# ReLU linear attention in chunks, then a block-quantised gated feed-forward layer

A Trainium2 kernel in raw Bass, and a series of changes to it. Each change is traced through the code, then its result is given.

Each sequence is walked in chunks of 128 tokens, and two chunks form a half whose V, Q and K projections are made ahead of use. PE runs the projections, scores, state products, transposes and feed-forward products into eight PSUM banks; ACT evacuates PSUM with copies, ReLU and SiLU, DVE does masks, states, normalisation and low parts, and Pool does scaling and quantised products. The feed-forward products of a chunk trail its attention by two to three steps, so one step mixes work of several chunks. Counting semaphores order the engines: each producer raises one per finished piece and consumers wait for counts, mostly computed from the chunk or half number. `Banks.take` records the last user of each PSUM bank and makes PE wait for that user's release before it writes there again.

## The inputs

The reference program's inputs, by name, type and shape:

~~~text
L0_attn_x: float32 [16, 512, 256]
L0_attn_Wq: float32 [256, 1024]
L0_attn_Wk: float32 [256, 1024]
L0_attn_Wv: float32 [256, 1024]
L0_attn_Wo: float32 [1024, 256]
L0_attn_bo: float32 [256]
L0_ffn_w_gate: float32 [704, 256]
L0_ffn_w_up: float32 [704, 256]
L0_ffn_w_down: float32 [256, 704]
~~~

## The kernel

This version passes the check below. Parts that the changes do not touch are left out, as marked.

~~~python
from contextlib import ExitStack
import concourse.bass as bass
from concourse import mybir
ALU = mybir.AluOpType
ACT = mybir.ActivationFunctionType
AX = mybir.AxisListType
F32 = mybir.dt.float32
F32R = mybir.dt.float32r
I32 = mybir.dt.int32
BF16 = mybir.dt.bfloat16
P = 128
HALF = 2
FP4_BLOCK = 16
QK_EPS = 0.001
LN_EPS = 1e-5
SCALE_FLOOR = 1e-12
SQUARE_SCALE = 2.0 ** 11 / 6.0 ** 0.5
SQUARE_SHIFT = 341.0 * 2.0 ** 14
TIE_DOWN = 1.0 - 2.0 ** -22
class Banks:
    def __init__(self, table):
        self.table = table
        self.last = {}
    def take(self, pe, key, seq, sem, value):
        k = self.table[key]
        if k in self.last:
            was, count, at = self.last[k]
            pe.wait_ge(was, count(at))
        self.last[k] = (sem, value, seq)
        return k
def in_turn(keys, banks):
    return {key: n % banks for n, key in enumerate(keys)}
def build_program(nc, x, Wq, Wk, Wv, Wo, bo, w_gate, w_up, w_down, out):
    SEQS, N, DIM = x.shape
    INNER = Wq.shape[1]
    FFN = w_gate.shape[0]
    DH = 64
    HEADS = INNER // DH
    PAIRS = HEADS // 2
    CHUNKS = N // P
    UNITS = CHUNKS // HALF
    ALL_CHUNKS = SEQS * CHUNKS
    ALL_HALVES = SEQS * UNITS
    KD = DIM // P
    KI = INNER // P
    KF = -(-FFN // P)
    FPAD = KF * P
    FH = FFN // 2
    VW = DH + 1
    XB, HB = DIM // FP4_BLOCK, FFN // FP4_BLOCK
    HALF_PAIRS = PAIRS // 2
    HALF_COLS = HALF_PAIRS * VW
    HQ_GROUPS = [(0, 4), (4, KF)]
# ... lines 54 to 56 left out
    with ExitStack() as ctx:
        def sb(name, shape, dt=F32):
            return ctx.enter_context(nc.sbuf_tensor(name, shape, dt))
        def sem(name):
            return ctx.enter_context(nc.semaphore(name))
        def sems(name, n):
            return [sem(f"{name}{k}") for k in range(n)]
# ... lines 64 to 110 left out
        banks_all = ctx.enter_context(nc.psum_tensor("bank", [P, 8, 512], F32))
# ... lines 112 to 135 left out
        crossed_done = sem("crossed_done")
        av_done, den_ready, attn_ready = sem("av_done"), sem("den_ready"), sem("attn_ready")
        kv_done, state_ready = sem("kv_done"), sem("state_ready")
        attn_turned, attnT_hi_ready, attnT_ready = sem("attn_turned"), sem("attnT_hi_ready"), sem("attnT_ready")
# ... lines 140 to 156 left out
        def side_by_side(name, c, n):
            k = bank_of[name, c, n]
            assert bank_of[name, c, n + 1] == k + 1
            return banks_all[:, k:k + 2, 0:HALF_COLS]
        def exists(n, count):
            return 0 <= n < count
        def run_steps(step):
# ... lines 164 to 169 left out
        for c in range(CHUNKS):
            odd, update = c % 2 == 1, c < CHUNKS - 1
            keys += [("none", "c", c)] * (c == 2) + [("late_kv", c, n) for n in range(2) if c]
            keys += [("x", c, 0)] * (not odd) + [("scores", c, n) for n in range(2 if update else 4)]
            keys += [("k", c, n) for n in range(2) if update] + [("xq", c, 0)]
            keys += [("v", c, n) for n in range(2)] + [("kv", c, n) for n in range(2) if update]
# ... lines 176 to 181 left out
        QK_ORDER = [0, 4, 2, 6, 1, 5, 3, 7]
# ... lines 183 to 191 left out
        def key_rows(pair, late):
            at = DH * ((pair >= PAIRS // 2) != late)
            return slice(at, at + DH)
        def query_rows(pair, late):
            at = DH * ((pair % 2 == 1) != late)
            return slice(at, at + DH)
        def probs_cols(pair, odd, late):
            at = 512 * odd + (2 * (pair % (PAIRS // 2)) + late) * DH
            return slice(at, at + DH)
        def early_cols(pair):
            at = pair % 2 * 3 * DH
            return slice(at, at + DH)
        def late_cols(pair):
            at = pair % 2 * 3 * DH + (1 + pair // (PAIRS // 2)) * DH
            return slice(at, at + DH)
        probs_banks = probs[:, 0:4 * 6 * DH].rearrange("p (n t) -> p n t", n=4)
        state_mid = probs[:, 1024:1024 + PAIRS * VW].rearrange("p (n e) -> p n e", e=VW)
        def key_order(pair):
            return slice(DH, 3 * DH) if pair >= PAIRS // 2 else slice(0, P)
        def key_cols(t, pair, late):
            at = t * P + DH * ((pair >= PAIRS // 2) != late)
            return slice(at, at + DH)
        ffn_jobs = [(which, j, 2 * DIM) for which in ("gate", "up") for j in range(KF // 2)]
        GATE_UP_JOBS = len(ffn_jobs)
        ffn_jobs += [("down", r, FFN) for r in range(KD)]
        JOBS_AT = {(0, "attend"): (0,), (0, "update"): (1,), (0, "end"): (2,), (1, "scores"): (3,),
                   (1, "project"): (4,), (1, "end"): (5,), (2, "update"): (6,), (2, "end"): (7,)}
        def jobs_at(g, place):
            return JOBS_AT.get((g, place), ())
        def first_turn_of(job):
            return job if job < GATE_UP_JOBS else GATE_UP_JOBS + (job - GATE_UP_JOBS) * len(HQ_GROUPS)
        w_scales = [h_scale[:], w_scale[:, 0, :], w_scale[:, 1, :], w_scale[:, 2, :]]
        w_stage = [hid[:], silu[:].rearrange("p h f -> p (h f)"), h_scaled[:]]
        W_BANKS = [("hq", 0, 0), ("hq", 0, 1), ("gate_up", 0, 2), ("xq", 1, 0), ("gate_up", 1, 0), ("gate_up", 1, 2),
# ... lines 226 to 241 left out
        def as_rows(t, k):
            return t.rearrange("p (k n) -> p k n", k=k)
        def flat_slots(t):
            return t.rearrange("p a t -> p (a t)")
# ... lines 246 to 255 left out
        def _(sp):
# ... lines 257 to 267 left out
            def load_attn_weight(n):
                sp.dma_start(attn_weights[n][0], rows[n]).then_inc(attn_w_loaded[n], 16)
# ... lines 270 to 297 left out
            def step(b, c):
                g, u = CHUNKS * b + c, UNITS * b + c // 2
                if c % 2 == 1 and exists(u + 2, ALL_HALVES):
                    load_x(u + 2, c // 2)
                if exists(g - 3, ALL_CHUNKS):
                    sp.wait_ge(out_ready, g - 2)
                    sp.dma_start(out_chunks[g - 3], out_sb[:, c % 2, :]).then_inc(out_stored[c % 2], 16)
            run_steps(step)
            for k in range(2):
                sp.wait_ge(out_stored[k], 16 * ALL_CHUNKS // 2)
        @block.tensor
        def _(pe):
# ... lines 310 to 315 left out
            def turn_x(b, c, u):
                pe.wait_ge(xn_ready, u + 1)
                k = banks.take(pe, ("x", c, 0), b, xT_ready, lambda b: 2 * (UNITS * b + c // 2 + 1) + 1 if c != "first" else 1)
                for kt in range(KD):
                    for t in range(HALF):
                        last = pe.transpose(turn[k][:, kt * HALF + t, :], xn[:, t, kt * P:(kt + 1) * P], ident[:])
                last.then_inc(xT_turned, 1)
            def project_v(b, c, u, t, first=0):
                for n in range(2):
                    pe.wait_ge(xT_hi_ready, 2 * u + n + 1)
                    cols = slice(n * 512, (n + 1) * 512)
                    k = banks.take(pe, ("v", c, first + n), b, v_ready,
                                   lambda b, n=n: 4 * (UNITS * b + c // 2 + 1) + 2 * t + n + 1 if c != "first"
                                   else 2 * t + n + 1)
                    dst = bank[k][:]
                    at = key_order(n * PAIRS // 2)
                    product(dst, lambda kt: xT_hi[:, kt, t, at], lambda kt: wv_hi[:, kt, cols], KD, first=True)
                    if c == "first" and not t:
                        pe.wait_ge(attn_w_ready, 2)
                    product(dst, lambda kt: xT_hi[:, kt, t, at], lambda kt: wv_lo[:, kt, cols], KD)
                    pe.wait_ge(xT_ready, 2 * u + n + 1)
                    product(dst, lambda kt: xT_lo[:, kt, t, at], lambda kt: wv_hi[:, kt, cols], KD, last=True
                            ).then_inc(v_projected, 1)
            def project_qk(b, c, u, n0, n1):
                pe.wait_ge(xT_ready, 2 * u + 2)
                for n in range(n0, n1):
                    k = banks.take(pe, ("qk", c, n), b, qk_relu,
                                   lambda b, n=n: PAIRS * (UNITS * b + c // 2 + 1) + n + 1 if c != "first" else n + 1)
                    for s in range(2):
                        at = slice((2 * QK_ORDER[n] + s) * P, (2 * QK_ORDER[n] + s + 1) * P)
                        dst = bank[k][:, s * HALF * P:(s + 1) * HALF * P]
                        to = key_order(max(2 * QK_ORDER[n] + s - PAIRS, 0))
                        product(dst, lambda kt: wqk_hi[:, kt, at], lambda kt: xT_hi[:, kt, :, to], KD, first=True)
                        product(dst, lambda kt: wqk_lo[:, kt, at], lambda kt: xT_hi[:, kt, :, to], KD)
                        last = product(dst, lambda kt: wqk_hi[:, kt, at], lambda kt: xT_lo[:, kt, :, to], KD, last=True)
                    last.then_inc(qk_projected, 1)
# ... lines 352 to 387 left out
                            for odd in range(2):
                                rows = slice(DH * odd, DH * odd + DH)
                                last = pe.matmul(bank[to[odd]][key_rows(pair, True), late_cols(pair)],
                                                 qkT[rows, PAIRS + pair, key_cols(t, pair, True)],
                                                 qkT[rows, pair, t * P + DH:(t + 1) * P], start=True, stop=True)
                    last.then_inc(scores_done, 2)
            def turn_k(b, c):
                t = c % 2
                for n in range(2):
                    k = banks.take(pe, ("k", c, n), b, k_ready, lambda b, n=n: 2 * ((CHUNKS - 1) * b + c) + n + 1)
                    for j in range(4):
                        last = pe.transpose(turn[k][:, j, :], qkT[:, PAIRS + 4 * n + j, t * P:(t + 1) * P], ident[:])
                    last.then_inc(k_turned, 1)
            def keys_by_values(c, kv, late):
                for j in range(HALF_PAIRS):
                    for n in range(2):
                        pair = j + HALF_PAIRS * n
                        rows = key_rows(pair, late)
                        for odd in range(2):
                            at = pair * P + DH * odd
                            last = pe.matmul(bank[kv[n]][DH * odd:DH * odd + DH, j * VW:(j + 1) * VW],
                                             k_tok[rows, at:at + DH], v1[c // 2][rows, c % 2, 2 * pair + odd, :],
                                             start=j == 0, stop=True, skip_group_check=True)
                return last
            def late_keys(b, c):
                kv = [banks.take(pe, ("late_kv", c, n), b, state_ready, lambda b: (CHUNKS - 1) * b + c)
                      for n in range(2)]
                keys_by_values(c - 1, kv, True).then_inc(kv_done, 1)
            def attend(b, c, g, u):
                pe.wait_ge(v_ready, 4 * (u + 1))
                v = v1[c // 2]
                def early_keys():
                    pe.wait_ge(k_ready, 2 * ((CHUNKS - 1) * b + c + 1))
                    kv = [banks.take(pe, ("kv", c, n), b, state_mid_ready, lambda b: (CHUNKS - 1) * b + c + 1)
                          for n in range(2)]
                    keys_by_values(c, kv, False).then_inc(kv_early_done, 1)
                if c == 0:
                    early_keys()
                to = [[banks.take(pe, ("av", c, 2 * half + odd), b, attn_ready,
                                  lambda b, half=half: 2 * (CHUNKS * b + c) + half + 1) for odd in range(2)]
                      for half in range(2)]
                def dst(pair, odd, late):
                    j = pair % HALF_PAIRS
                    return bank[to[pair // HALF_PAIRS][odd]][query_rows(pair, late), j * VW:(j + 1) * VW]
                def probs_by_values(pair, odd, late, first):
                    rows = key_rows(pair, late)
                    return pe.matmul(dst(pair, odd, late), probs[rows, probs_cols(pair, odd, late)],
                                     v[rows, c % 2, 2 * pair + odd, :], start=first and pair % HALF_PAIRS < 2,
                                     stop=False, skip_group_check=True)
                pe.wait_ge(probs_ready, 4 * g + 4)
                for first in (True, False):
                    if c and not first:
                        early_keys()
                    for half in range(2):
                        if not first:
                            pe.wait_ge(late_keys_done, 2 * ((CHUNKS - 1) * b + c) + half + 1)
                        for pair in range(HALF_PAIRS * half, HALF_PAIRS * (half + 1)):
                            for odd in range(2):
                                last = probs_by_values(pair, odd, first != (half != odd), first)
                        if first:
                            last.then_inc(late_keys_done, 1)
                for late in (False, True):
                    if not late and c == 0:
                        continue
                    if late:
                        pe.wait_ge(state_mid_ready, (CHUNKS - 1) * b + c + 1)
                    else:
                        pe.wait_ge(state_ready, (CHUNKS - 1) * b + c)
                    held = state_mid if late else state[:]
                    at = c % 2 * P + late * DH
                    for half in range(2):
                        for pair in range(HALF_PAIRS * half, HALF_PAIRS * (half + 1)):
                            for odd in range(2):
                                rows = slice(DH * odd, DH * odd + DH)
                                last = pe.matmul(dst(pair, odd, late), qkT[rows, pair, at:at + DH],
                                                 held[rows, pair, :], start=False, stop=late, skip_group_check=True)
                        if late:
                            last.then_inc(av_done, 1)
            def last_attend(b, c, g, u):
                pe.wait_ge(v_ready, 4 * (u + 1))
                pe.wait_ge(state_ready, (CHUNKS - 1) * (b + 1))
                v = v1[c // 2]
                to = [[banks.take(pe, ("av", c, 2 * half + odd), b, attn_ready,
                                  lambda b, half=half: 2 * (CHUNKS * b + c) + half + 1) for odd in range(2)]
                      for half in range(2)]
                def dst(pair, odd, late):
                    j = pair % HALF_PAIRS
                    return bank[to[pair // HALF_PAIRS][odd]][query_rows(pair, late), j * VW:(j + 1) * VW]
                for crossed in (True, False):
                    for j in range(HALF_PAIRS):
                        for odd in range(2):
                            pair = j + HALF_PAIRS * (crossed != (odd == 1))
                            rows = slice(DH * odd, DH * odd + DH)
                            for late in (False, True):
                                at = c % 2 * P + late * DH
                                last = pe.matmul(dst(pair, odd, late), qkT[rows, pair, at:at + DH],
                                                 state[rows, pair, :], start=j == 0, stop=False,
                                                 skip_group_check=True)
                    if crossed:
                        last.then_inc(crossed_done, 1)
                pe.wait_ge(probs_ready, 4 * g + 4)
                pe.wait_ge(crossed_done, b + 1)
                for j in range(0, HALF_PAIRS, 2):
                    for odd in range(2):
                        for pair in (j, j + 1, j + HALF_PAIRS, j + 1 + HALF_PAIRS):
                            rows = key_rows(pair, False)
                            pe.matmul(dst(pair, odd, False), probs_banks[rows, j + odd, early_cols(pair)],
                                      v[rows, c % 2, 2 * pair + odd, :],
                                      start=False, stop=False, skip_group_check=True)
                for half in range(2):
                    for j in range(0, HALF_PAIRS, 2):
                        for odd in range(2):
                            for pair in (HALF_PAIRS * half + j, HALF_PAIRS * half + j + 1):
                                last = pe.matmul(dst(pair, odd, True), probs_banks[:, j + odd, late_cols(pair)],
                                                 v[:, c % 2, 2 * pair + odd, :],
                                                 start=False, stop=True, skip_group_check=True)
                    last.then_inc(av_done, 1)
            def turn_attn(b, c, g, n):
                pe.wait_ge(attn_ready, 2 * (g + 1))
# ... lines 507 to 526 left out
            def gate_up(b, c, g, half):
                cols = slice(half * FH, (half + 1) * FH)
                pe.wait_ge(xqT_hi_ready, g + 1)
                for s, (w_hi, w_lo, done, used) in enumerate(((wg_hi, wg_lo, gate_done, silu_ready),
# ... lines 531 to 537 left out
                    product(dst, lambda kt: xqT_lo[:, kt, :], lambda kt: w_hi[:, kt, cols], KD, last=True
                            ).then_inc(done, 1)
            def turn_hq(b, c, g, n):
                pe.wait_ge(hq_ready, g + 1)
                k = banks.take(pe, ("hq", c, n), b, hqT_ready, lambda b: 2 * (CHUNKS * b + c - 3) + n + 1)
                k0, k1 = HQ_GROUPS[n]
                for kt in range(k0, k1):
                    last = pe.transpose(turn[k][:, kt - k0, :], hq[:, kt * P:(kt + 1) * P], ident[:])
                last.then_inc(hq_turned, 1)
# ... lines 547 to 549 left out
                pe.wait_ge(hqT_hi_ready, 2 * (g + 1))
                product(dst, lambda kt: hqT_hi[:, kt, :], lambda kt: wd_hi[:, kt, :], KF, first=True)
                product(dst, lambda kt: hqT_hi[:, kt, :], lambda kt: wd_lo[:, kt, :], KF)
                pe.wait_ge(hqT_ready, 2 * (g + 1))
                product(dst, lambda kt: hqT_lo[:, kt, :], lambda kt: wd_hi[:, kt, :], KF, last=True
                        ).then_inc(down_done, 1)
            pe.wait_ge(constants_ready, 6)
            turn_x(0, "first", 0)
            pe.wait_ge(wv_hi_ready, 2)
            for t in range(HALF):
                project_v(0, "first", 0, t, 2 * t)
            pe.wait_ge(attn_w_ready, 4)
            project_qk(0, "first", 0, 0, PAIRS)
            def turn_weights(jobs):
                for job in jobs:
                    pe.wait_ge(ffn_w_quantized, job + 1)
                    for m, (blocks, *_) in enumerate(ffn_turns(ffn_jobs[job])):
                        m += first_turn_of(job)
                        k = banks.take(pe, W_BANKS[m], 0, ffn_w_ready, lambda b, m=m: m + 1)
                        for col, place in blocks:
                            last = pe.transpose(turn[k][:, place, :], hq[:, col:col + P], ident[:])
                        last.then_inc(ffn_w_turned, 1)
            def step(b, c):
                g, u = CHUNKS * b + c, UNITS * b + c // 2
                now, gated, downed = exists(g, ALL_CHUNKS), exists(g - 2, ALL_CHUNKS), exists(g - 3, ALL_CHUNKS)
                following = exists(u + 1, ALL_HALVES)
                project = c % 2 == 1 and now and following
                last = now and not following
                if c % 2 == 0 and following:
                    turn_x(b, c, u + 1)
                if last:
                    turn_xq(b, c, g - 2)
                    for n in range(2):
                        turn_hq(b, c, g - 3, n)
                if now:
                    if c:
                        late_keys(b, c)
                    if c < CHUNKS - 1:
                        scores(b, c, g, u)
                        turn_k(b, c)
                    else:
                        last_scores(b, c, g, u)
                turn_weights(jobs_at(g, "scores"))
                if gated and not last:
                    turn_xq(b, c, g - 2)
                if last:
                    down(b, c, g - 3)
                if now:
                    if following:
                        project_v(b, c, u + 1, c % 2)
                    if c < CHUNKS - 1:
                        attend(b, c, g, u)
                    else:
                        last_attend(b, c, g, u)
                turn_weights(jobs_at(g, "attend"))
                turn_weights(jobs_at(g, "update"))
                if g in (2, 3):
                    pe.wait_ge(ffn_w_ready, first_turn_of(GATE_UP_JOBS if g == 2 else len(ffn_jobs)))
                for n in range(2):
                    if project:
                        project_qk(b, c, u + 1, 2 * n, 2 * n + 2)
                    if downed and (following or not gated):
                        turn_hq(b, c, g - 3, n)
                turn_weights(jobs_at(g, "project"))
                for n in range(2):
                    if gated:
                        gate_up(b, c, g - 2, n)
                    if now:
                        turn_attn(b, c, g, n)
                if downed and gated and not now:
                    for n in range(2):
                        turn_hq(b, c, g - 3, n)
                if project:
                    project_qk(b, c, u + 1, 4, PAIRS)
                if downed and not last:
                    down(b, c, g - 3)
                if now:
                    if g == 0:
                        pe.wait_ge(wo_w_ready, 2)
                    project_out(b, c, g)
                turn_weights(jobs_at(g, "end"))
            run_steps(step)
        @block.scalar
        def _(act):
            def flat(t):
                return t.rearrange("p j t -> p (j t)")
            def evacuate_v(c, u, t, par, first=0):
                for n in range(2):
                    act.wait_ge(v_projected, 4 * u + 2 * t + n + 1)
                    act.activation(v1[par][:, t, n * 8:n * 8 + 8, 0:DH],
                                   bank[bank_of["v", c, first + n]][:].rearrange("p (h e) -> p h e", e=DH),
                                   ACT.Copy).then_inc(v_ready, 1)
            def relu_qk(c, u, n):
                m = QK_ORDER[n]
                act.wait_ge(qk_projected, PAIRS * u + n + 1)
                act.activation(flat(qkT[:, 2 * m:2 * m + 2, :]), bank[bank_of["qk", c, n]][:], ACT.Relu
                               ).then_inc(qk_relu, 1)
# ... lines 647 to 669 left out
            def square_weights(job):
                act.wait_ge(ffn_w_step, 4 * job + 4)
                cols = ffn_jobs[job][2]
                act.activation(w_square[:, job % 2, 0:cols], w_stage[job % 3][:, 0:cols], ACT.Square,
                               scale=SQUARE_SCALE).then_inc(ffn_w_square, 1)
# ... lines 675 to 734 left out
            def step(b, c):
                g, u = CHUNKS * b + c, UNITS * b + c // 2
                now, normed = exists(g, ALL_CHUNKS), exists(g - 1, ALL_CHUNKS)
                gated, downed = exists(g - 2, ALL_CHUNKS), exists(g - 3, ALL_CHUNKS)
                following = exists(u + 1, ALL_HALVES)
                project = c % 2 == 1 and now and following
                if not now:
                    tail(b, c)
                    return
                last = not following
                def high_attn(n):
                    act.wait_ge(attn_turned, 2 * g + n + 1)
# ... lines 747 to 753 left out
                def high_xq():
                    act.wait_ge(xq_turned, g - 1)
                    act.activation(flat(xqT_hi[:]), flat(turn[bank_of["xq", c, 0]][:, 0:KD, :]),
                                   ACT.Copy).then_inc(xqT_hi_ready, 1)
                if c % 2 == 0 and following:
                    high_x(c, u + 1)
                if last:
                    high_xq()
                    for n in range(2):
                        high_hq(n)
                if now and c < CHUNKS - 1:
                    for n in range(2):
                        act.wait_ge(k_turned, 2 * ((CHUNKS - 1) * b + c) + n + 1)
                        act.activation(k_tok[:, n * 512:(n + 1) * 512], flat(turn[bank_of["k", c, n]][:]),
                                       ACT.Copy).then_inc(k_ready, 1)
                high_ffn_weights(jobs_at(g, "scores"))
                if g == 0:
                    square_weights(3)
                if gated and not last:
                    high_xq()
                if normed:
                    act.wait_ge(ln2_shift, g)
                    act.activation(xn2[:], x2[:, (c - 1) % CHUNKS, :], ACT.Identity, bias=shift2[:],
                                   scale=rstd2[:]).then_inc(xn2_ready, 1)
                if now and following:
                    evacuate_v(c, u + 1, c % 2, 1 - c // 2)
                if normed:
                    act.wait_ge(x_scaled_ready, g)
                    act.activation(x_square[:], x_scaled[:], ACT.Square, scale=SQUARE_SCALE
                                   ).then_inc(x_square_ready, 1)
                high_ffn_weights(jobs_at(g, "attend"))
                high_ffn_weights(jobs_at(g, "update"))
                if g == 1:
                    square_weights(5)
                for n in range(2):
                    if project:
                        relu_qk(c, u + 1, 2 * n)
                        relu_qk(c, u + 1, 2 * n + 1)
                    if downed and not last:
                        high_hq(n)
                    if g == 1 and n == 1:
                        square_weights(6)
                high_ffn_weights(jobs_at(g, "project"))
                if g == 2:
                    act.wait_ge(ffn_w_quantized, len(ffn_jobs))
                for half in range(2):
                    if gated:
                        act.wait_ge(gate_done, 2 * (g - 2) + half + 1)
                        if downed:
                            act.wait_ge(hid_ready, 2 * (g - 3) + half + 1)
                        act.activation(silu[:, half, :], bank[bank_of["gate_up", c, 2 * half]][:, 0:FH],
                                       ACT.Silu).then_inc(silu_ready, 1)
                    if now:
                        high_attn(half)
                if project:
                    for n in range(4, PAIRS):
                        relu_qk(c, u + 1, n)
                if g < 2:
                    square_weights(4 if g == 0 else 7)
                if gated:
                    act.wait_ge(h_scaled_ready, g - 1)
                    act.activation(h_square[:], h_scaled[:], ACT.Square, scale=SQUARE_SCALE
                                   ).then_inc(h_square_ready, 1)
                if c % 2 == 1 and now and exists(u + 2, ALL_HALVES):
                    normalize_x(u + 2, c // 2)
                high_ffn_weights(jobs_at(g, "end"))
            run_steps(step)
        @block.gpsimd
        def _(pool):
# ... lines 823 to 852 left out
            def add_bias(u, par):
                pool.wait_ge(x_loaded[par], 16 * (u // 2 + 1))
                if u >= 2:
                    pool.wait_ge(x2_ready, 2 * u - 2)
                pool.tensor_tensor(x_bias[par][:], x_in[par][:],
                                   bias_row[:].rearrange("p (a d) -> p a d", a=1).broadcast_to([P, HALF, DIM]),
                                   ALU.add).then_inc(x_bias_ready, 1)
            def blocks(t, n):
                return t.rearrange("p (n k) -> p n k", k=FP4_BLOCK)
            def each(t, n):
                return t.rearrange("p (n a) -> p n a", a=1).broadcast_to([P, n, FP4_BLOCK])
            def scale_h(n):
                pool.wait_ge(h_grid_ready, n + 1)
                pool.tensor_tensor(blocks(hq[:, 0:FFN], HB), blocks(h_scaled[:], HB), each(h_scale[:], HB),
                                   ALU.mult).then_inc(hq_ready, 1)
            def scale_weights(jobs):
                for job in jobs:
                    cols = ffn_jobs[job][2]
                    nb = cols // FP4_BLOCK
                    pool.wait_ge(ffn_w_grid, 2 * job + 2)
                    if job:
                        pool.wait_ge(ffn_w_turned, first_turn_of(job))
                    pool.tensor_tensor(blocks(hq[:, 0:cols], nb), blocks(w_stage[job % 3][:, 0:cols], nb),
                                       each(w_scales[job % 4][:, 0:nb], nb), ALU.mult).then_inc(ffn_w_quantized, 1)
            def add_eps(u, n):
                at = qkT[:, 2 * QK_ORDER[n]:2 * QK_ORDER[n] + 2, :].rearrange("p j t -> p (j t)")
                pool.wait_ge(qk_relu, PAIRS * u + n + 1)
                pool.tensor_scalar(at, at, QK_EPS, 1.0, ALU.add, ALU.mult).then_inc(qk_ready, 1)
            rstd_1(0)
            rstd_1(1)
            for n in range(5):
                add_eps(0, n)
            scale_weights((0,))
            for n in range(5, PAIRS):
                add_eps(0, n)
            pool.wait_ge(bias_loaded, 16)
            add_bias(0, 0)
            def step(b, c):
                g, u = CHUNKS * b + c, UNITS * b + c // 2
                project = c % 2 == 1 and exists(g, ALL_CHUNKS) and exists(u + 1, ALL_HALVES)
                if g == 0:
                    scale_weights((1, 2))
                if exists(g - 1, ALL_CHUNKS):
                    pool.wait_ge(ln2_var, g)
                    pool.tensor_tensor(rstd2[:], var2[:], minus_half[:, 0:1], ALU.pow).then_inc(ln2_rstd, 1)
                    pool.wait_ge(ln2_rstd, g)
                    pool.tensor_tensor(shift2[:], minus_mean2[:], rstd2[:], ALU.mult).then_inc(ln2_shift, 1)
                    if g == 1:
                        scale_weights((4,))
                    pool.wait_ge(x_grid_ready, g)
                    if g >= 2:
                        pool.wait_ge(xq_turned, g - 1)
                    pool.tensor_tensor(blocks(xq[:], XB), blocks(x_scaled[:], XB), each(x_scale[:], XB),
                                       ALU.mult).then_inc(xq_ready, 1)
                    if g == 2:
                        scale_weights((7,))
                if c % 2 == 0 and exists(u + 1, ALL_HALVES):
                    add_bias(u + 1, 1 - c // 2)
                if c % 2 == 1 and exists(g - 3, ALL_CHUNKS) and g < ALL_CHUNKS - 2:
                    scale_h(g - 3)
                if g == 0:
                    scale_weights((3,))
                if project:
                    for n in range(4):
                        add_eps(u + 1, n)
                    if g == 1:
                        scale_weights((5,))
                    for n in range(4, 6):
                        add_eps(u + 1, n)
                if c % 2 == 1 and exists(u + 2, ALL_HALVES) and exists(g, ALL_CHUNKS):
                    rstd_1(u + 2)
                if project:
                    for n in range(6, PAIRS):
                        add_eps(u + 1, n)
                if g == 1:
                    scale_weights((6,))
                if exists(g - 2, ALL_CHUNKS) and (c % 2 == 1 or g >= ALL_CHUNKS - 2):
                    if g >= ALL_CHUNKS:
                        pool.wait_ge(hq_turned, 2 * (g - 2))
                    scale_h(g - 2)
            run_steps(step)
        @block.vector
        def _(dve):
            def flat(t):
                return t.rearrange("p j t -> p (j t)")
            def blocks(t):
                return t.rearrange("p (n k) -> p n k", k=FP4_BLOCK)
            def each(t, n, width):
                return t.rearrange("p (n a) -> p n a", a=1).broadcast_to([P, n, width])
            def low(dst, src, hi, sem, value, done):
                dve.wait_ge(sem, value)
                dve.tensor_tensor(dst, src, hi.bitcast(F32), ALU.subtract).then_inc(done, 1)
# ... lines 945 to 1048 left out
            def step(b, c):
                g, u = CHUNKS * b + c, UNITS * b + c // 2
                now, normed = exists(g, ALL_CHUNKS), exists(g - 1, ALL_CHUNKS)
                gated, downed = exists(g - 2, ALL_CHUNKS), exists(g - 3, ALL_CHUNKS)
                par = c // 2
                def is_step(n):
                    return g == n
# ... lines 1056 to 1069 left out
                def low_attn(n):
                    low(flat(attnT_lo[:, 4 * n:4 * n + 4, :]), flat(turn[bank_of["attn", c, n]][:]),
                        flat(attnT_hi[:, 4 * n:4 * n + 4, :]), attnT_hi_ready, 2 * g + n + 1, attnT_ready)
# ... lines 1073 to 1076 left out
                def add_early():
                    got = side_by_side("kv", c, 0)
                    held, mid = (t.rearrange("p (n j) e -> p n (j e)", n=2) for t in (state[:], state_mid))
                    dve.wait_ge(kv_early_done, (CHUNKS - 1) * b + c + 1)
                    if c == 0:
                        dve.tensor_copy(mid, got).then_inc(state_mid_ready, 1)
                    else:
                        dve.tensor_tensor(mid, held, got, ALU.add).then_inc(state_mid_ready, 1)
                def add_late():
# ... lines 1086 to 1089 left out
                    dve.tensor_tensor(held, mid, got, ALU.add).then_inc(state_ready, 1)
                def round_h(n):
                    round_end(h_scaled[:], h_square[:], h_square_ready, h_round, h_grid_ready, n)
                def normalize(half):
                    got = side_by_side("av", c, 2 * half).rearrange("p o (j e) -> p o j e", e=VW)
                    inv = inv_den[:, 8 * half:8 * half + 8].rearrange("p (o j a) -> p o j a", o=2, a=1)
                    to = attn[:, half * 512:(half + 1) * 512].rearrange("p (j o e) -> p o j e", o=2, e=DH)
                    dve.wait_ge(av_done, 2 * g + half + 1)
                    dve.reciprocal(inv, got[:, :, :, DH:VW]).then_inc(den_ready, 1)
                    dve.wait_ge(den_ready, 2 * g + half + 1)
                    dve.tensor_tensor(to, got[:, :, :, 0:DH], inv.broadcast_to([P, 2, HALF_PAIRS, DH]),
                                      ALU.mult).then_inc(attn_ready, 1)
                following = exists(u + 1, ALL_HALVES)
                last = now and not following
                norm = c % 2 == 1 and now and exists(u + 2, ALL_HALVES)
                def low_xq():
                    low(flat(xqT_lo[:]), flat(turn[bank_of["xq", c, 0]][:, 0:KD, :]), flat(xqT_hi[:]),
                        xqT_hi_ready, g - 1, xqT_ready)
# ... lines 1108 to 1116 left out
                def end_x():
                    round_end(x_scaled[:], x_square[:], x_square_ready, x_round, x_grid_ready, g - 1)
# ... lines 1119 to 1128 left out
                def residual():
                    dve.wait_ge(down_done, g - 2)
                    if g >= 5:
                        dve.wait_ge(out_stored[c % 2], 16 * ((g - 3) // 2))
                    dve.tensor_tensor(out_sb[:, c % 2, :], bank[bank_of["down", c, 0]][:, 0:DIM],
                                      x2[:, (c - 3) % CHUNKS, :], ALU.add).then_inc(out_ready, 1)
                if not now:
                    if normed:
                        dve.wait_ge(ln2_stats, g)
# ... lines 1138 to 1146 left out
                        residual()
                        round_h(g - 2)
                    elif gated:
                        low_xq()
                        for half in range(2):
# ... lines 1152 to 1154 left out
                        for n in range(2):
                            low_hq(n)
                        round_h(g - 2)
                        residual()
                    else:
# ... lines 1160 to 1162 left out
                    return
                if c % 2 == 0 and following:
                    low_x(c, u + 1)
                if last:
                    low_xq()
                    for n in range(2):
                        low_hq(n)
                if now and c:
                    add_late()
                if normed:
                    dve.wait_ge(ln2_stats, g)
                if now:
                    mask(0)
                if normed:
                    variance()
                if now:
                    for n in range(1, 2 if c < CHUNKS - 1 else 4):
                        mask(n)
                if is_step(0):
                    quantize_begin(3)
                if is_step(1):
                    quantize_end(4)
                    quantize_begin(5)
                if gated and not last:
                    low_xq()
                if normed:
                    begin_x()
                if is_step(1):
                    quantize_end(5)
                low_ffn_weights(jobs_at(g, "scores"))
                if last:
                    residual()
                if now and c < CHUNKS - 1:
                    add_early()
                if normed:
                    end_x()
                if downed and c % 2 == 1 and not last:
                    round_h(g - 3)
                if now:
                    normalize(0)
                    normalize(1)
                low_ffn_weights(jobs_at(g, "attend"))
                if is_step(0):
                    quantize_end(3)
                if is_step(1):
                    quantize_begin(6)
                low_ffn_weights(jobs_at(g, "update"))
                if downed and not last:
                    for n in range(2):
                        low_hq(n)
                if is_step(1):
                    quantize_end(6)
                low_ffn_weights(jobs_at(g, "project"))
                for half in range(2):
                    if gated:
                        gated_by_silu(half)
                    if now:
                        low_attn(half)
                if is_step(0):
                    quantize_begin(4)
                if is_step(1):
                    quantize_begin(7)
                if gated:
                    begin_h()
                if norm:
                    ln1_begin(u + 2, par)
                    dve.wait_ge(ln1_stats, u + 3)
                if norm:
                    ln1_var_of(u + 2)
                if gated and (c % 2 == 1 or last):
                    round_h(g - 2)
                if downed and not last:
                    residual()
                if now:
# ... lines 1237 to 1246 left out
_INS = ["L0_attn_x", "L0_attn_Wq", "L0_attn_Wk", "L0_attn_Wv", "L0_attn_Wo", "L0_attn_bo",
        "L0_ffn_w_gate", "L0_ffn_w_up", "L0_ffn_w_down"]
def kernel(**inputs):
# ... lines 1250 to 1255 left out
    for name in _INS:
        a = _np.ascontiguousarray(inputs[name])
        arrays[f"in_{name}"] = a
        args.append(nc.dram_tensor(f"in_{name}", a.shape, _mybir.dt.from_np(a.dtype), kind="ExternalInput").ap())
    args.append(nc.dram_tensor("out", inputs["L0_attn_x"].shape, _mybir.dt.float32, kind="ExternalOutput").ap())
# ... lines 1261 to 1264 left out
~~~

## The check

Each version is built for the chip and then run in the instruction-level simulator with its race detector on. The run must end, and the outputs must be finite and agree with the reference within bounds. A version can fail by a data race (a PSUM bank conflict among them), a semaphore race, a deadlock, NaN or inf, wrong values, a read of memory that it has not written, or a refusal by the build. The simulator fills memory that was never written with NaN and refuses most reads of bytes that still belong to an earlier tile.

## Change 1, to the kernel above

This one passes the check and is taken as given; some later changes start from it.

~~~diff
--- before.py
+++ after.py
@@ -575,6 +575,12 @@
                 following = exists(u + 1, ALL_HALVES)
                 project = c % 2 == 1 and now and following
                 last = now and not following
+                def between():
+                    if c == 1 and project:
+                        project_qk(b, c, u + 1, 0, 1)
+                    if c == 2 and downed and following:
+                        for n in range(2):
+                            turn_hq(b, c, g - 3, n)
                 if c % 2 == 0 and following:
                     turn_x(b, c, u + 1)
                 if last:
~~~

## Change 2, to the kernel above

~~~diff
--- before.py
+++ after.py
@@ -787,6 +787,8 @@
                     square_weights(5)
                 for n in range(2):
                     if project:
+                        if c == 1 and n == 0:
+                            act.wait_ge(av_done, 2 * (g + 1))
                         relu_qk(c, u + 1, 2 * n)
                         relu_qk(c, u + 1, 2 * n + 1)
                     if downed and not last:
~~~

The change makes ACT wait for `av_done` to reach `2 * (g + 1)` before the first `relu_qk` of a step with `c == 1`. Two things are to be checked: whether PE can finish `attend` for chunk `g` without any work that ACT issues after this wait, and whether `av_done` has advanced by exactly two per chunk in every sequence, so that the value names that chunk.

In a step with `c == 1`, PE issues `attend(b, c, g, u)` and after it `project_qk(b, c, u + 1, 2 * n, 2 * n + 2)`. Right behind the new wait, `relu_qk` has `act.wait_ge(qk_projected, PAIRS * u + n + 1)`, called with `u + 1` and n = 0, which is 9 in step 1. That increment rides on a matmul that stands behind all of `attend` in PE's stream. The TensorE page of the Trainium skill states that matmuls complete in program order, so when `qk_projected` reaches 9, `av_done` has its increments from `attend`. The new wait asks for nothing that the next line does not already ask for, so it closes no circle.

In `attend` the pass with `late` true runs for every `c`, since `continue` skips only the early pass at `c == 0`. It raises `av_done` once per half. `last_attend` also raises it once per half. Four chunks give 8 per sequence, so step 1 waits for 4 and step 5 for 8 + 4 = 12. Each value names the last late matmul of chunk `g`.

Verdict: it passes the check.

Result: the version passed the check.

## Change 3, on top of change 1

~~~diff
--- before.py
+++ after.py
@@ -413,7 +413,7 @@
                 kv = [banks.take(pe, ("late_kv", c, n), b, state_ready, lambda b: (CHUNKS - 1) * b + c)
                       for n in range(2)]
                 keys_by_values(c - 1, kv, True).then_inc(kv_done, 1)
-            def attend(b, c, g, u):
+            def attend(b, c, g, u, between):
                 pe.wait_ge(v_ready, 4 * (u + 1))
                 v = v1[c // 2]
                 def early_keys():
@@ -450,6 +450,7 @@
                     if not late and c == 0:
                         continue
                     if late:
+                        between()
                         pe.wait_ge(state_mid_ready, (CHUNKS - 1) * b + c + 1)
                     else:
                         pe.wait_ge(state_ready, (CHUNKS - 1) * b + c)
@@ -604,7 +605,7 @@
                     if following:
                         project_v(b, c, u + 1, c % 2)
                     if c < CHUNKS - 1:
-                        attend(b, c, g, u)
+                        attend(b, c, g, u, between)
                     else:
                         last_attend(b, c, g, u)
                 turn_weights(jobs_at(g, "attend"))
@@ -613,8 +614,8 @@
                     pe.wait_ge(ffn_w_ready, first_turn_of(GATE_UP_JOBS if g == 2 else len(ffn_jobs)))
                 for n in range(2):
                     if project:
-                        project_qk(b, c, u + 1, 2 * n, 2 * n + 2)
-                    if downed and (following or not gated):
+                        project_qk(b, c, u + 1, 2 * n + (c == 1 and n == 0), 2 * n + 2)
+                    if downed and ((following and c != 2) or not gated):
                         turn_hq(b, c, g - 3, n)
                 turn_weights(jobs_at(g, "project"))
                 for n in range(2):
@@ -905,6 +906,8 @@
                     pool.tensor_tensor(shift2[:], minus_mean2[:], rstd2[:], ALU.mult).then_inc(ln2_shift, 1)
                     if g == 1:
                         scale_weights((4,))
+                    if c % 2 == 1 and exists(g - 3, ALL_CHUNKS) and g < ALL_CHUNKS - 2:
+                        scale_h(g - 3)
                     pool.wait_ge(x_grid_ready, g)
                     if g >= 2:
                         pool.wait_ge(xq_turned, g - 1)
@@ -914,8 +917,6 @@
                         scale_weights((7,))
                 if c % 2 == 0 and exists(u + 1, ALL_HALVES):
                     add_bias(u + 1, 1 - c // 2)
-                if c % 2 == 1 and exists(g - 3, ALL_CHUNKS) and g < ALL_CHUNKS - 2:
-                    scale_h(g - 3)
                 if g == 0:
                     scale_weights((3,))
                 if project:
@@ -1200,10 +1201,10 @@
                     residual()
                 if now and c < CHUNKS - 1:
                     add_early()
+                if downed and c % 2 == 1 and not last:
+                    round_h(g - 3)
                 if normed:
                     end_x()
-                if downed and c % 2 == 1 and not last:
-                    round_h(g - 3)
                 if now:
                     normalize(0)
                     normalize(1)
~~~

The change calls `between` before the late state products in `attend`, moving one `project_qk` and two `turn_hq` there, and moves `scale_h(g - 3)` and `round_h(g - 3)` earlier on Pool and DVE. Two things are to be checked: whether Pool overwrites `hq` only after its previous chunk is turned, and whether `relu_qk` overwrites `qkT` only after the late products of `attend` have read it.

Pool's `scale_h(n)` writes `hq` after `pool.wait_ge(h_grid_ready, n + 1)`. In step 5 the moved call writes chunk 2, where `hq` last held chunk 1. DVE issues `round_h(2)` in step 5, behind the `residual()` of step 4, which waits `dve.wait_ge(down_done, g - 2)`, a count of 2. PE issues chunk 1's `down` after its `turn_hq`, and matmuls complete in program order, so chunk 1 is turned before chunk 2 is written. This place holds.

In step 1 `between()` now issues `project_qk(b, c, u + 1, 0, 1)` ahead of the late state products. Its last matmul raises `qk_projected` from 8 to 9. ACT's `relu_qk` for n = 0 waits for exactly 9 and then writes `qkT[:, 0:2, :]`, because `QK_ORDER[0]` is 0.

PE still has to read `qkT[rows, pair, at:at + DH]` with `at` = 128 + 64 = 192, for pairs 0 and 1 among others. The count 9 says nothing about matmuls issued after it. The ReLU write is unordered against those reads, and the late products can take the next half's queries.

Verdict: it fails with a data race.

Result: the version failed with a data race.

~~~text
RaceCondition: Single-core race (core 0)
WRITE(qkT) without proper synchronization with prior op READ(qkT) which is PE instruction #437, but this WRITE is only synchronized with PE instructions through #436.
Prior Instruction I-827 :  PE Matmult wait:S[state_mid_ready]>=2 out=[dt.float32@bank_set+263680:[[4096, 64], [1, 65]]] in=[dt.float32@probs_set+1024:[[1544, 64], [1, 65]], dt.float32@qkT_set+192:[[4096, 64], [1, 64]]] start_tensor_calc=False stop_tensor_calc=True tile_size=(64, 64) tile_position=(0, 64) 
Current Instruction I-21165 : ACT Activation wait:S[qk_projected]>=9 out=[dt.float32@qkT_set:[[4096, 128], [1, 512]]] in=[dt.float32@bank_set+3584:[[4096, 128], [1, 512]], 0, 1, 0] func=ActivationFunctionType.Relu  update:S[qk_relu]++1
~~~

## Change 4, on top of change 1

~~~diff
--- before.py
+++ after.py
@@ -413,7 +413,7 @@
                 kv = [banks.take(pe, ("late_kv", c, n), b, state_ready, lambda b: (CHUNKS - 1) * b + c)
                       for n in range(2)]
                 keys_by_values(c - 1, kv, True).then_inc(kv_done, 1)
-            def attend(b, c, g, u):
+            def attend(b, c, g, u, between):
                 pe.wait_ge(v_ready, 4 * (u + 1))
                 v = v1[c // 2]
                 def early_keys():
@@ -450,6 +450,7 @@
                     if not late and c == 0:
                         continue
                     if late:
+                        between()
                         pe.wait_ge(state_mid_ready, (CHUNKS - 1) * b + c + 1)
                     else:
                         pe.wait_ge(state_ready, (CHUNKS - 1) * b + c)
@@ -604,7 +605,7 @@
                     if following:
                         project_v(b, c, u + 1, c % 2)
                     if c < CHUNKS - 1:
-                        attend(b, c, g, u)
+                        attend(b, c, g, u, between)
                     else:
                         last_attend(b, c, g, u)
                 turn_weights(jobs_at(g, "attend"))
@@ -613,8 +614,8 @@
                     pe.wait_ge(ffn_w_ready, first_turn_of(GATE_UP_JOBS if g == 2 else len(ffn_jobs)))
                 for n in range(2):
                     if project:
-                        project_qk(b, c, u + 1, 2 * n, 2 * n + 2)
-                    if downed and (following or not gated):
+                        project_qk(b, c, u + 1, 2 * n + (c == 1 and n == 0), 2 * n + 2)
+                    if downed and ((following and c != 2) or not gated):
                         turn_hq(b, c, g - 3, n)
                 turn_weights(jobs_at(g, "project"))
                 for n in range(2):
@@ -793,6 +794,8 @@
                     square_weights(5)
                 for n in range(2):
                     if project:
+                        if c == 1 and n == 0:
+                            act.wait_ge(av_done, 2 * (g + 1))
                         relu_qk(c, u + 1, 2 * n)
                         relu_qk(c, u + 1, 2 * n + 1)
                     if downed and not last:
@@ -905,6 +908,8 @@
                     pool.tensor_tensor(shift2[:], minus_mean2[:], rstd2[:], ALU.mult).then_inc(ln2_shift, 1)
                     if g == 1:
                         scale_weights((4,))
+                    if c % 2 == 1 and exists(g - 3, ALL_CHUNKS) and g < ALL_CHUNKS - 2:
+                        scale_h(g - 3)
                     pool.wait_ge(x_grid_ready, g)
                     if g >= 2:
                         pool.wait_ge(xq_turned, g - 1)
@@ -1200,10 +1205,10 @@
                     residual()
                 if now and c < CHUNKS - 1:
                     add_early()
+                if downed and c % 2 == 1 and not last:
+                    round_h(g - 3)
                 if normed:
                     end_x()
-                if downed and c % 2 == 1 and not last:
-                    round_h(g - 3)
                 if now:
                     normalize(0)
                     normalize(1)
~~~

The change calls `between` inside `attend`, makes ACT wait on `av_done` before the first `relu_qk` at `c == 1`, moves `round_h(g - 3)` ahead of `end_x`, and adds an earlier `scale_h(g - 3)` on Pool. Two things are to be checked: whether the `av_done` wait orders `relu_qk` after the last `qkT` reads of `attend`, and whether `scale_h` writes `hq` and raises `hq_ready` once per chunk.

`attend` raises `av_done` once per half in its late pass, and `last_attend` does so once per half too, so the count is 2 * (g + 1) when chunk `g` is through. The last increment sits on the final late matmul, and PE matmuls complete in program order. ACT waits for it before the first `relu_qk` at `c == 1`, so the write of `qkT[:, 0:2, :]` follows every `qkT` read of `attend`, although `between` projects early. This place holds.

On Pool the diff adds `scale_h(g - 3)` ahead of `pool.wait_ge(x_grid_ready, g)`, while the call after `add_bias` stays. In step 3 both are `scale_h(0)`. Each waits for `h_grid_ready` at 1, which one `round_h(0)` satisfies for both. Between them stand the waits for `x_grid_ready` and `xq_turned` and the `xq` product, none of which depends on the first call's `hq_ready`.

The Trainium skill's GPSIMD page states that a Pool instruction does not hold back the next, so the second write of `hq[:, 0:FFN]` races with the first. The extra increment also shifts the count: `hq_ready` reaches 2 before `scale_h(1)`, so the `hq_ready` wait of chunk 1's `turn_hq` no longer stands for `scale_h(1)`.

Verdict: it fails with a data race.

Result: the version failed with a data race.

~~~text
RaceCondition: Single-core race (core 0)
WRITE(hq) without proper synchronization with prior op WRITE(hq) which is Pool instruction #58, but this WRITE is only synchronized with Pool instructions through #57.
Prior Instruction I-23843 :  PL TensorTensor wait:S[h_grid_ready]>=1 out=[dt.float32@hq_set:[[768, 128], [1, 704]]] in=[dt.float32@h_scaled_set:[[704, 128], [1, 704]], dt.float32@h_scale_set:[[44, 128], [1, 44], [0, 16]]] op=AluOpType.mult  update:S[hq_ready]++1
Current Instruction I-23848 :  PL TensorTensor wait:S[h_grid_ready]>=1 out=[dt.float32@hq_set:[[768, 128], [1, 704]]] in=[dt.float32@h_scaled_set:[[704, 128], [1, 704]], dt.float32@h_scale_set:[[44, 128], [1, 44], [0, 16]]] op=AluOpType.mult  update:S[hq_ready]++1
~~~

## Change 5, on top of change 1

~~~diff
--- before.py
+++ after.py
@@ -413,7 +413,7 @@
                 kv = [banks.take(pe, ("late_kv", c, n), b, state_ready, lambda b: (CHUNKS - 1) * b + c)
                       for n in range(2)]
                 keys_by_values(c - 1, kv, True).then_inc(kv_done, 1)
-            def attend(b, c, g, u):
+            def attend(b, c, g, u, between):
                 pe.wait_ge(v_ready, 4 * (u + 1))
                 v = v1[c // 2]
                 def early_keys():
@@ -604,7 +604,7 @@
                     if following:
                         project_v(b, c, u + 1, c % 2)
                     if c < CHUNKS - 1:
-                        attend(b, c, g, u)
+                        attend(b, c, g, u, between)
                     else:
                         last_attend(b, c, g, u)
                 turn_weights(jobs_at(g, "attend"))
@@ -613,8 +613,8 @@
                     pe.wait_ge(ffn_w_ready, first_turn_of(GATE_UP_JOBS if g == 2 else len(ffn_jobs)))
                 for n in range(2):
                     if project:
-                        project_qk(b, c, u + 1, 2 * n, 2 * n + 2)
-                    if downed and (following or not gated):
+                        project_qk(b, c, u + 1, 2 * n + (c == 1 and n == 0), 2 * n + 2)
+                    if downed and ((following and c != 2) or not gated):
                         turn_hq(b, c, g - 3, n)
                 turn_weights(jobs_at(g, "project"))
                 for n in range(2):
@@ -793,6 +793,8 @@
                     square_weights(5)
                 for n in range(2):
                     if project:
+                        if c == 1 and n == 0:
+                            act.wait_ge(av_done, 2 * (g + 1))
                         relu_qk(c, u + 1, 2 * n)
                         relu_qk(c, u + 1, 2 * n + 1)
                     if downed and not last:
@@ -905,6 +907,8 @@
                     pool.tensor_tensor(shift2[:], minus_mean2[:], rstd2[:], ALU.mult).then_inc(ln2_shift, 1)
                     if g == 1:
                         scale_weights((4,))
+                    if c % 2 == 1 and exists(g - 3, ALL_CHUNKS) and g < ALL_CHUNKS - 2:
+                        scale_h(g - 3)
                     pool.wait_ge(x_grid_ready, g)
                     if g >= 2:
                         pool.wait_ge(xq_turned, g - 1)
@@ -914,8 +918,6 @@
                         scale_weights((7,))
                 if c % 2 == 0 and exists(u + 1, ALL_HALVES):
                     add_bias(u + 1, 1 - c // 2)
-                if c % 2 == 1 and exists(g - 3, ALL_CHUNKS) and g < ALL_CHUNKS - 2:
-                    scale_h(g - 3)
                 if g == 0:
                     scale_weights((3,))
                 if project:
@@ -1200,10 +1202,10 @@
                     residual()
                 if now and c < CHUNKS - 1:
                     add_early()
+                if downed and c % 2 == 1 and not last:
+                    round_h(g - 3)
                 if normed:
                     end_x()
-                if downed and c % 2 == 1 and not last:
-                    round_h(g - 3)
                 if now:
                     normalize(0)
                     normalize(1)
~~~

The change passes `between` to `attend`, drops its `project_qk` and `turn_hq` calls from their old places, adds an ACT wait on `av_done`, and moves `scale_h(g - 3)` and `round_h(g - 3)` earlier. Two things are to be checked: whether `h_grid_ready` for chunk `g - 3` can arrive before Pool issues its `xq` product, and whether `qk_projected` and `hq_turned` still reach every count awaited.

In step g DVE now issues `round_h(g - 3)` before `end_x()`, and Pool issues `scale_h(g - 3)` before the `xq` product. `round_h` takes `h_square_ready`, which ACT raises for that chunk in step g - 1. The `low_xq()` ahead of it waits for `xqT_hi_ready` at `g - 1`, one short of the product that Pool is about to make. The grid can therefore arrive first, and this place holds.

`attend` receives `between`, but its body gains no call. In step 1 the loop starts at `2 * n + (c == 1 and n == 0)` = 1, so n = 0 is never projected and `banks.take` for `("qk", c, n)` never runs for it. ACT's `relu_qk` for n = 0 still waits for 9, which the product for n = 1 supplies, and reads the bank that the table gives to n = 0.

`banks.last` still names the bank's earlier user, so `take` does not make the next PE writer of that bank wait for `qk_relu`. Its write and ACT's read meet unordered in one bank, a collision by the Trainium skill's PSUM page. The lost increment also leaves `qk_projected` at 15 where n = 7 needs 16, but ACT comes to that wait after its read for n = 0.

Verdict: it fails with a data race.

Result: the version failed with a data race.

~~~text
PsumBankConflict: PSUM bank conflict (core 0): PE WRITE(bank) and the earlier Activation READ(bank) both use PSUM bank 7, partitions 0-31, and nothing orders them: the earlier instruction is Activation instruction #47 and engine PE is only synchronized with Activation instructions through #46. Two engines may not access one 2048-byte PSUM bank within the same 32-partition quadrant at the same time, reads included and whether or not their bytes overlap (here partitions 0-127 on Activation and 0-127 on PE): the bank is one single-ported RAM per partition and the hardware does not arbitrate. On trn2 the NEFF runs to completion and NRT reports TRAINIUM_NC_ERROR_TYPE_PSUM_COLLISION (NRT_EXEC_COMPLETED_WITH_ERR, code 1004), a colliding read can return corrupted data and a colliding Activation or DVE write is mostly dropped; measured for every pairing of a PE write, an Activation read or write and a DVE read or write in one block, clean across quadrants and across banks. Order the two with a semaphore wait, or put them on different banks. (neuron-cc's scheduler fences such pairs, in a pass concourse does not run; Tile serializes the accesses to each PSUM bank.)
[cut]
~~~
